# A change to a kernel

A Trainium2 kernel in raw Bass. Each change is traced through the code before it is run; then its result is given, and at the end why.

## The inputs

From the reference program:

~~~python
kernel_name = 'mk_dlrm_tower_d1_rec_r8_3bea3f'
~~~

The reference program's inputs, by name, type and shape:

~~~text
r_dense_features: float32 [2048, 128]
ids: int32 [2048, 26]
tbl_0: float32 [12500, 128]
tbl_1: float32 [125000, 128]
tbl_2: float32 [1250, 128]
tbl_3: float32 [12500, 128]
tbl_4: float32 [12500, 128]
tbl_5: float32 [12500, 128]
tbl_6: float32 [1250, 128]
tbl_7: float32 [12500, 128]
tbl_8: float32 [1250, 128]
tbl_9: float32 [12500, 128]
tbl_10: float32 [1000, 128]
tbl_11: float32 [1250, 128]
tbl_12: float32 [12500, 128]
tbl_13: float32 [1250, 128]
tbl_14: float32 [1000, 128]
tbl_15: float32 [1250, 128]
tbl_16: float32 [12500, 128]
tbl_17: float32 [1000, 128]
tbl_18: float32 [1000, 128]
tbl_19: float32 [1000, 128]
tbl_20: float32 [1000, 128]
tbl_21: float32 [1250, 128]
tbl_22: float32 [1250, 128]
tbl_23: float32 [1250, 128]
tbl_24: float32 [1000, 128]
tbl_25: float32 [1000, 128]
W_top1: float32 [607, 512]
b_top1: float32 [512]
W_top2: float32 [512, 256]
b_top2: float32 [256]
W_top3: float32 [256, 1]
~~~

## The kernel

This version passes the check below.

~~~python
import numpy as np
import concourse.bass as bass
import concourse.mybir as mybir
from contextlib import ExitStack
FP32 = mybir.dt.float32
FP32R = mybir.dt.float32r
INT32 = mybir.dt.int32
UINT32 = mybir.dt.uint32
ALU = mybir.AluOpType
ACT = mybir.ActivationFunctionType
BATCH, D = 2048, 128
TABLE_ROWS = [12500, 125000, 1250, 12500, 12500, 12500, 1250, 12500, 1250, 12500, 1000, 1250, 12500,
              1250, 1000, 1250, 12500, 1000, 1000, 1000, 1000, 1250, 1250, 1250, 1000, 1000]
N_TABLES = len(TABLE_ROWS)
HID1, HID2 = 512, 256
ONEHOT_ROWS = 1000
ONEHOT = [f for f in range(N_TABLES) if TABLE_ROWS[f] == ONEHOT_ROWS][:7]
GATHERED = [f for f in range(N_TABLES) if f not in ONEHOT]
NO, NG = len(ONEHOT), len(GATHERED)
F = 1 + N_TABLES
ORDER = [0] + [1 + f for f in GATHERED] + [1 + f for f in ONEHOT]
TILE = 128
TILES = BATCH // TILE
SC = 4
SUPERS = TILES // SC
SCB = SC * TILE
S4 = 4
GRP = TILE // S4
KROWS = 125
KT = ONEHOT_ROWS // KROWS
HALF = F // 2
JEXT = F + HALF
PI = 9
NP3 = F // PI
PAIRS = PI * HALF
TRF = 4
NTR = -(-NG // TRF)
GPB = 4
NGR = GRP // GPB
RING = 4
def dlrm_tower(nc, dense_t, idx_rows, ids_onehot, tables, w_dense, w_pairs, b1, w2, b2, w3, out):
    ctx = ExitStack()
    with ctx:
        def sb(name, shape, dt=FP32):
            return ctx.enter_context(nc.sbuf_tensor(name, shape, dt))
        def ps(name, shape):
            return ctx.enter_context(nc.psum_tensor(name, shape, FP32))
        def sem(name):
            return ctx.enter_context(nc.semaphore(name))
        rows = sb("rows", [128, SC, NG, D])
        idx_all = sb("idx_all", [128, TILES * NG], INT32)
        idx = sb("idx", [128, SC, NG], INT32)
        feat = sb("feat", [128, 2, GRP, S4, F])
        picked = sb("picked", [128, NO, SCB])
        tab_hi = sb("tab_hi", [KROWS, NO, KT, D], FP32R)
        tab_lo = sb("tab_lo", [KROWS, NO, KT, D], FP32R)
        ids_bc = sb("ids_bc", [KROWS, NO, SCB], INT32)
        onehot = sb("onehot", [KROWS, RING, SCB], FP32R)
        row_int = sb("row_int", [KROWS, KT], INT32)
        row_no = sb("row_no", [KROWS, KT])
        gram = sb("gram", [S4 * F, S4 * F, GRP])
        pairs = sb("pairs", [PAIRS, 2, NP3, TILE])
        dense = sb("dense", [128, BATCH])
        wd = feat[:, 1].rearrange("p g s f -> p (g s f)")[:, 0:2 * HID1].rearrange("p (h n) -> p h n", h=2)
        wds = sb("wds", [128, HID1])
        wp = sb("wp", [PAIRS, NP3, HID1])
        w2s = sb("w2s", [128, HID1 // 128, HID2])
        w3s = sb("w3s", [128, HID2 // 128])
        b1s = sb("b1s", [128, HID1 // 128])
        b2s = sb("b2s", [128, HID2 // 128])
        h1 = sb("h1", [128, HID1 // 128, TILE])
        h2 = sb("h2", [128, HID2 // 128, TILE])
        y = sb("y", [1, BATCH])
        ident = sb("ident", [128, 128])
        scratch = [nc.dram_tensor(f"gram_scratch{p}", [S4, (F + 1) * JEXT * GRP], FP32, kind="Internal").ap()
                   for p in range(2)]
        ps_tr = ps("ps_tr", [128, 2, 512])
        ps_gr = ps("ps_gr", [128, 2, 512])
        ps_oh = ps("ps_oh", [128, 2, 512])
        ps_l1 = ps("ps_l1", [128, 512])
        ps_l2 = ps("ps_l2", [128, 512])
        idx_in = sem("idx_in")
        tile_begun = sem("tile_begun")
        idx_set = sem("idx_set")
        rows_in = [sem(f"rows_in{t}") for t in range(SC)]
        tab_in = [sem(f"tab_in{n}") for n in range(4)]
        tab_h = sem("tab_h")
        tab_l = sem("tab_l")
        ids_in = sem("ids_in")
        w_in = sem("w_in")
        dense_in = sem("dense_in")
        rowno_i = sem("rowno_i")
        rowno_f = sem("rowno_f")
        ident0 = sem("ident0")
        ident1 = sem("ident1")
        wds_ok = sem("wds_ok")
        oh_set = sem("oh_set")
        oh_used = sem("oh_used")
        pick_sb = sem("pick_sb")
        tr_ps = sem("tr_ps")
        tr_sb = [sem("tr_sb_act"), sem("tr_sb_dve")]
        side = sem("side")
        gr_ps = sem("gr_ps")
        gr_sb = [sem("gr_sb_act"), sem("gr_sb_dve")]
        scr_in = sem("scr_in")
        pairs_in = [sem("pairs_in0"), sem("pairs_in1")]
        l1_ps = sem("l1_ps")
        l1_sb = sem("l1_sb")
        l2_ps = sem("l2_ps")
        l2_sb = sem("l2_sb")
        l3_ps = sem("l3_ps")
        y_sb = sem("y_sb")
        y_out = sem("y_out")
        W_IN = 16 * 6
        SCRW = 16 * 2 * S4
        PRW = 16 * NP3 * S4
        def fills(par, n):
            return (n + 1 - par) // 2
        def tr_copy(t, j):
            n = min(TRF, NG - TRF * j)
            f0 = 1 + TRF * j
            return (feat[:, t % 2, :, :, f0:f0 + n].rearrange("d g s f -> d f s g"),
                    ps_tr[:, (NTR * t + j) % 2, 0:n * TILE].rearrange("d (f s g) -> d f s g", f=n, s=S4))
        def gr_copy(q):
            return (gram[:, :, GPB * q:GPB * q + GPB],
                    ps_gr[0:S4 * F, q % 2, 0:GPB * S4 * F].rearrange("p (g c) -> p c g", g=GPB))
        block = ctx.enter_context(nc.Block())
        @block.sync
        def _(sp):
            def load_ids(k):
                sp.dma_start(ids_bc[:], ids_onehot[:, bass.ds(k * SCB, SCB)].unsqueeze(0)
                             .to_broadcast([KROWS, NO, SCB])).then_inc(ids_in, 16)
            sp.dma_start(idx_all[:], idx_rows).then_inc(idx_in, 16)
            load_ids(0)
            for n in range(NO):
                if n >= 4:
                    sp.wait_ge(tab_l, n - 3)
                sp.dma_start(rows[0:KROWS, 2 + n % 2, 8 * (n // 2 % 2):8 * (n // 2 % 2) + 8, :],
                             tables[ONEHOT[n]].rearrange("(p k) d -> p k d", k=KT)).then_inc(tab_in[n % 4], 16)
            sp.dma_start(dense[:], dense_t).then_inc(dense_in, 16)
            def superchunk(k, first, last):
                for t in range(SC):
                    tile = SC * k + t
                    n_gram = sp.compute_val(NGR // 2 * (tile + 1))
                    n_back = sp.compute_val(PRW * (2 * k + t // 2))
                    n_scratch = sp.compute_val(SCRW * (tile + 1))
                    n_layer1 = None if first and t < 2 else sp.compute_val(tile - 1)
                    if t == SC - 1 and not last:
                        sp.wait_ge(oh_set, NO * KT * (k + 1))
                        load_ids(k + 1)
                    sp.wait_ge(gr_sb[0], n_gram)
                    sp.wait_ge(gr_sb[1], n_gram)
                    if not (first and t < 2):
                        sp.wait_ge(l1_ps, n_layer1)
                        sp.wait_ge(pairs_in[t % 2], n_back)
                    for s in range(S4):
                        block_s = gram[F * s:F * s + F, F * s:F * s + F, :]
                        to = scratch[t % 2][s, 0:F * JEXT * GRP].rearrange("(i j g) -> i j g", i=F, j=JEXT)
                        sp.dma_start(to[:, 0:F, :], block_s).then_inc(scr_in, 16)
                        sp.dma_start(to[F - HALF:F, F:JEXT, :],
                                     gram[F * s + F - HALF:F * s + F, F * s:F * s + HALF, :]).then_inc(scr_in, 16)
                    sp.wait_ge(scr_in, n_scratch)
                    for a in range(NP3):
                        for s in range(S4):
                            at = (a * PI * (JEXT + 1) + 1) * GRP
                            skew = scratch[t % 2][s, at:at + PI * (JEXT + 1) * GRP].rearrange(
                                "(i k g) -> i k g", i=PI, k=JEXT + 1)[:, 0:HALF, :]
                            sp.dma_start(pairs[:, t % 2, a, GRP * s:GRP * s + GRP], skew).then_inc(pairs_in[t % 2], 16)
            superchunk(0, True, False)
            with sp.Fori(1, SUPERS - 1) as k:
                superchunk(k, False, False)
            superchunk(SUPERS - 1, False, True)
            sp.wait_ge(y_sb, TILES)
            sp.dma_start(out.rearrange("b o -> o b"), y[:]).then_inc(y_out, 16)
            sp.wait_ge(y_out, 16)
        @block.gpsimd
        def _(pool):
            def superchunk(k, first):
                for t in range(SC):
                    tile = SC * k + t
                    if not first:
                        pool.wait_ge(tr_ps, NTR * (tile - SC + 1))
                    nc.gpsimd.tensor_copy(idx[:, t, :], idx_all[:, bass.ds(tile * NG, NG)]).then_inc(idx_set, 1)
                    pool.wait_ge(idx_set, tile + 1)
                    pool.sem_inc(tile_begun, 1)
                    if first and t == 2:
                        pool.wait_ge(tab_l, NO)
                    for n, f in enumerate(GATHERED):
                        pool.indirect_dma_start(
                            out=rows[:, t, n, :], out_offset=None, in_=tables[f],
                            in_offset=bass.IndirectOffsetOnAxis(ap=idx[:, t, n:n + 1].bitcast(UINT32), axis=0),
                        ).then_inc(rows_in[t], 16)
            nc.gpsimd.iota(row_int[:], pattern=[[1, KT]], base=0, channel_multiplier=KT).then_inc(rowno_i, 1)
            nc.gpsimd.memset(ident[:], 0.0).then_inc(ident0, 1)
            pool.wait_ge(ident0, 1)
            nc.gpsimd.affine_select(out=ident[:], in_=ident[:], compare_op=ALU.not_equal, fill=1.0, base=0,
                                    pattern=[[-1, 128]], channel_multiplier=1).then_inc(ident1, 1)
            pool.wait_ge(idx_in, 16)
            superchunk(0, True)
            with pool.Fori(1, SUPERS) as k:
                superchunk(k, False)
        @block.scalar
        def _(act):
            act.dma_start(wd, w_dense.rearrange("(h p) n -> p h n", h=2)).then_inc(w_in, 16)
            act.dma_start(wp[:], w_pairs.rearrange("(a p) n -> p a n", a=NP3)).then_inc(w_in, 16)
            act.dma_start(w2s[:], w2.rearrange("(c p) n -> p c n", p=128)).then_inc(w_in, 16)
            with nc.allow_non_contiguous_dma(reason="a few columns"):
                act.dma_start(w3s[:], w3.rearrange("(c p) o -> p (c o)", p=128)).then_inc(w_in, 16)
                act.dma_start(b1s[:], b1.rearrange("(c p) -> p c", p=128)).then_inc(w_in, 16)
                act.dma_start(b2s[:], b2.rearrange("(c p) -> p c", p=128)).then_inc(w_in, 16)
            for n in range(NO):
                act.wait_ge(tab_in[n % 4], 16 * (n // 4 + 1))
                act.copy(tab_hi[:, n], rows[0:KROWS, 2 + n % 2, 8 * (n // 2 % 2):8 * (n // 2 % 2) + 8, :]).then_inc(tab_h, 1)
            act.wait_ge(w_in, W_IN)
            def pick_out(k, first):
                for n in range(NO):
                    act.wait_ge(oh_used, KT * (NO * k + n + 1))
                    if n == 0 and not first:
                        act.wait_ge(side, 2 * SC * k)
                    act.copy(picked[:, n, :], ps_oh[:, n % 2, :]).then_inc(pick_sb, 1)
            def relu1(tile):
                for c in range(HID1 // 128):
                    if c == 0:
                        act.wait_ge(l1_ps, tile + 1)
                    act.activation(h1[:, c, :], ps_l1[:, c * TILE:(c + 1) * TILE], ACT.Relu,
                                   bias=b1s[:, c:c + 1]).then_inc(l1_sb, 1)
            def superchunk(k, first):
                pick_out(k, first)
                for t in range(SC):
                    tile = SC * k + t
                    if first and t == 1:
                        act.wait_ge(wds_ok, 1)
                    for j in range(NTR):
                        if (NTR * t + j) % 2 == 0:
                            if j < 2 and not (first and t < 2):
                                act.wait_ge(gr_ps, NGR * (tile - 1))
                            act.wait_ge(tr_ps, NTR * tile + j + 1)
                            act.copy(*tr_copy(t, j)).then_inc(tr_sb[0], 1)
                    for q in range(0, NGR, 2):
                        if q == 0:
                            act.wait_ge(scr_in, SCRW * tile)
                        act.wait_ge(gr_ps, NGR * tile + q + 1)
                        act.copy(*gr_copy(q)).then_inc(gr_sb[0], 1)
                        if q == NGR - 4 and not (first and t < 2):
                            relu1(tile - 2)
            superchunk(0, True)
            with act.Fori(1, SUPERS) as k:
                superchunk(k, False)
            relu1(TILES - 2)
            relu1(TILES - 1)
        @block.vector
        def _(dve):
            dve.wait_ge(rowno_i, 1)
            nc.vector.tensor_copy(row_no[:], row_int[:]).then_inc(rowno_f, 1)
            dve.wait_ge(rowno_f, 1)
            for n in range(NO):
                dve.wait_ge(tab_h, n + 1)
                nc.vector.tensor_tensor(tab_lo[:, n], rows[0:KROWS, 2 + n % 2, 8 * (n // 2 % 2):8 * (n // 2 % 2) + 8, :],
                                        tab_hi[:, n].bitcast(FP32), ALU.subtract).then_inc(tab_l, 1)
            def make_onehots(k, first):
                dve.wait_ge(ids_in, 16 * (k + 1))
                for n in range(NO):
                    for kt in range(KT):
                        m = n * KT + kt
                        if not (first and m < RING):
                            dve.wait_ge(oh_used, NO * KT * k + m + 1 - RING)
                        nc.vector.tensor_scalar(onehot[:, m % RING, :], ids_bc[:, n, :], row_no[:, kt:kt + 1], None,
                                                ALU.is_equal).then_inc(oh_set, 1)
            def relu2(tile):
                for c in range(HID2 // 128):
                    if c == 0:
                        dve.wait_ge(l2_ps, tile + 1)
                    nc.vector.tensor_scalar(h2[:, c, :], ps_l2[:, c * TILE:(c + 1) * TILE], b2s[:, c:c + 1], 0.0,
                                            ALU.add, ALU.max).then_inc(l2_sb, 1)
            def take_y(tile):
                dve.wait_ge(l3_ps, tile + 1)
                nc.vector.tensor_copy(y[:, bass.ds(tile * TILE, TILE)],
                                      ps_l2[0:1, HID2:HID2 + TILE]).then_inc(y_sb, 1)
            def superchunk(k, first):
                make_onehots(k, first)
                if first:
                    dve.wait_ge(w_in, W_IN)
                    nc.vector.tensor_tensor(wds[:], wd[:, 0], wd[:, 1], ALU.add).then_inc(wds_ok, 1)
                    dve.wait_ge(dense_in, 16)
                for t in range(SC):
                    tile = SC * k + t
                    if not (first and t < 2):
                        dve.wait_ge(gr_ps, NGR * (tile - 1))
                    nc.vector.tensor_copy(feat[:, t % 2, :, :, 0].rearrange("d g s -> d s g"),
                                          dense[:, bass.ds(tile * TILE, TILE)].rearrange("d (s g) -> d s g", s=S4)
                                          ).then_inc(side, 1)
                    if t == 0:
                        dve.wait_ge(pick_sb, NO * (k + 1))
                    nc.vector.tensor_copy(feat[:, t % 2, :, :, 1 + NG:F].rearrange("d g s f -> d f s g"),
                                          picked[:, :, t * TILE:(t + 1) * TILE].rearrange("d f (s g) -> d f s g", s=S4)
                                          ).then_inc(side, 1)
                    for j in range(NTR):
                        if (NTR * t + j) % 2 == 1:
                            dve.wait_ge(tr_ps, NTR * tile + j + 1)
                            nc.vector.tensor_copy(*tr_copy(t, j)).then_inc(tr_sb[1], 1)
                    for q in range(1, NGR, 2):
                        if q == 1:
                            dve.wait_ge(scr_in, SCRW * tile)
                        if q == NGR - 1 and not (first and t < 2):
                            relu2(tile - 2)
                        dve.wait_ge(gr_ps, NGR * tile + q + 1)
                        nc.vector.tensor_copy(*gr_copy(q)).then_inc(gr_sb[1], 1)
                    if not (first and t < 2):
                        take_y(tile - 2)
            superchunk(0, True)
            with dve.Fori(1, SUPERS) as k:
                superchunk(k, False)
            for tile in range(TILES - 2, TILES):
                relu2(tile)
                take_y(tile)
        @block.tensor
        def _(pe):
            def pick(k, first):
                for n in range(NO):
                    if first and n < 2:
                        pass
                    elif n < 2:
                        pe.wait_ge(pick_sb, NO * k)
                    else:
                        pe.wait_ge(pick_sb, NO * k + n - 1)
                    if first:
                        pe.wait_ge(tab_l, n + 1)
                    for kt in range(KT):
                        m = n * KT + kt
                        pe.wait_ge(oh_set, NO * KT * k + m + 1)
                        pe.matmul(ps_oh[:, n % 2, :], tab_hi[:, n, kt, :], onehot[:, m % RING, :],
                                  start=(kt == 0), stop=False)
                        last = pe.matmul(ps_oh[:, n % 2, :], tab_lo[:, n, kt, :], onehot[:, m % RING, :],
                                         start=False, stop=(kt == KT - 1))
                        last.then_inc(oh_used, 1)
            def layer1(tile, par, n_par):
                pe.wait_ge(pairs_in[par], PRW * n_par)
                for c in range(HID1 // 128):
                    cols = slice(c * 128, (c + 1) * 128)
                    to = ps_l1[:, cols]
                    pe.matmul(to, wds[:, cols], dense[:, bass.ds(tile * TILE, TILE)], start=True, stop=False)
                    for a in range(NP3):
                        last = pe.matmul(to, wp[:, a, cols], pairs[:, par, a, :], start=False, stop=(a == NP3 - 1))
                last.then_inc(l1_ps, 1)
            def layer2(tile):
                pe.wait_ge(l1_sb, HID1 // 128 * (tile + 1))
                for m in range(HID2 // 128):
                    for c in range(HID1 // 128):
                        last = pe.matmul(ps_l2[:, m * TILE:(m + 1) * TILE], w2s[:, c, m * 128:(m + 1) * 128], h1[:, c, :],
                                         start=(c == 0), stop=(c == HID1 // 128 - 1))
                last.then_inc(l2_ps, 1)
            def layer3(tile):
                pe.wait_ge(l2_sb, HID2 // 128 * (tile + 1))
                for m in range(HID2 // 128):
                    last = pe.matmul(ps_l2[0:1, HID2:HID2 + TILE], w3s[:, m:m + 1], h2[:, m, :],
                                     start=(m == 0), stop=(m == HID2 // 128 - 1))
                last.then_inc(l3_ps, 1)
            def superchunk(k, first):
                pick(k, first)
                for t in range(SC):
                    tile = SC * k + t
                    mlp = not (first and t < 2)
                    pe.wait_ge(rows_in[t], 16 * NG * (k + 1))
                    for j in range(NTR):
                        n = NTR * t + j
                        if not (first and n < 2):
                            pe.wait_ge(tr_sb[n % 2], (NTR * SC // 2) * k + fills(n % 2, n))
                        for i in range(min(TRF, NG - TRF * j)):
                            last = pe.transpose(ps_tr[:, n % 2, i * TILE:(i + 1) * TILE],
                                                rows[:, t, TRF * j + i, :], ident[:])
                        last.then_inc(tr_ps, 1)
                    done = NTR * (t + 1)
                    pe.wait_ge(tr_sb[0], (NTR * SC // 2) * k + fills(0, done))
                    pe.wait_ge(tr_sb[1], (NTR * SC // 2) * k + fills(1, done))
                    pe.wait_ge(side, 2 * (tile + 1))
                    for q in range(NGR):
                        if not (first and t == 0 and q < 2):
                            pe.wait_ge(gr_sb[q % 2], NGR // 2 * tile + q // 2)
                        for i in range(GPB):
                            g = q * GPB + i
                            four = feat[:, t % 2, g].rearrange("d s f -> d (s f)")
                            last = pe.matmul(ps_gr[0:S4 * F, q % 2, i * S4 * F:(i + 1) * S4 * F], four, four,
                                             start=True, stop=True)
                        last.then_inc(gr_ps, 1)
                        if mlp and q == NGR - 3:
                            if first and t == 2:
                                pe.wait_ge(w_in, W_IN)
                                pe.wait_ge(wds_ok, 1)
                            else:
                                pe.wait_ge(l1_sb, HID1 // 128 * (tile - 2))
                            layer1(tile - 2, t % 2, 2 * k + t // 2)
                        if mlp and q == NGR - 2:
                            if not (first and t == 2):
                                pe.wait_ge(y_sb, tile - 2)
                            layer2(tile - 2)
                        if mlp and q == NGR - 1:
                            layer3(tile - 2)
            pe.wait_ge(ident1, 1)
            superchunk(0, True)
            with pe.Fori(1, SUPERS) as k:
                superchunk(k, False)
            for tile in range(TILES - 2, TILES):
                pe.wait_ge(l1_sb, HID1 // 128 * tile)
                layer1(tile, tile % 2, tile // 2 + 1)
                pe.wait_ge(y_sb, tile)
                layer2(tile)
                layer3(tile)
def kernel(**inputs):
    import concourse.bacc as bacc
    from concourse.bass_utils import run_bass_kernel_spmd
    a = {n: np.asarray(v) for n, v in inputs.items()}
    pair_row = np.zeros((F, F), np.int64)
    i0, i1 = np.triu_indices(F, k=1)
    pair_row[i0, i1] = D + np.arange(len(i0))
    order = []
    for i in range(F):
        for k in range(1, HALF + 1):
            i_ref, j_ref = ORDER[i], ORDER[(i + k) % F]
            order.append(pair_row[min(i_ref, j_ref), max(i_ref, j_ref)])
    w1 = a["W_top1"]
    n_pairs = len(order)
    arrays = {
        "dense_t": a["r_dense_features"].T,
        "idx_rows": a["ids"][:, GATHERED].reshape(TILES, TILE, NG).transpose(1, 0, 2).reshape(TILE, TILES * NG),
        "ids_onehot": a["ids"][:, ONEHOT].T,
        "w_dense": np.concatenate([w1[:D], w1[D + n_pairs:]]),
        "w_pairs": w1[np.array(order)],
        "b1": a["b_top1"], "w2": a["W_top2"], "b2": a["b_top2"], "w3": a["W_top3"],
    }
    arrays.update({f"tbl_{f}": a[f"tbl_{f}"] for f in range(N_TABLES)})
    arrays = {n: np.ascontiguousarray(v) for n, v in arrays.items()}
    nc = bacc.Bacc("TRN2", target_bir_lowering=False, num_devices=1)
    ap = {n: nc.dram_tensor(n, v.shape, mybir.dt.from_np(v.dtype), kind="ExternalInput").ap() for n, v in arrays.items()}
    out = nc.dram_tensor("y_out", (BATCH, 1), FP32, kind="ExternalOutput").ap()
    dlrm_tower(nc, ap["dense_t"], ap["idx_rows"], ap["ids_onehot"], [ap[f"tbl_{f}"] for f in range(N_TABLES)],
               ap["w_dense"], ap["w_pairs"], ap["b1"], ap["w2"], ap["b2"], ap["w3"], out)
    r = run_bass_kernel_spmd(nc, [arrays], core_ids=[0])
    return r.results[0]["y_out"]
~~~

## The check

Each version is built for the chip and then run in the instruction-level simulator with its race detector on. The run must end, and the outputs must be finite and agree with the reference within bounds. A version can fail by a data race, a semaphore race, a deadlock, NaN or inf, wrong values, a read of memory that it has not written, or a refusal by the build. The simulator fills memory that was never written with NaN and refuses most reads of bytes that still belong to an earlier tile.

## Change 1, to the kernel above

~~~diff
--- before.py
+++ after.py
@@ -35,9 +35,12 @@
 PAIRS = PI * HALF
 TRF = 4
 NTR = -(-NG // TRF)
+Q_L1, Q_L2, Q_L3 = 3, 5, 7
 GPB = 4
 NGR = GRP // GPB
 RING = 4
+BATCH_OH = RING // 2
+BATCHES = KT // BATCH_OH
 def dlrm_tower(nc, dense_t, idx_rows, ids_onehot, tables, w_dense, w_pairs, b1, w2, b2, w3, out):
     ctx = ExitStack()
     with ctx:
@@ -146,7 +149,7 @@
                     n_scratch = sp.compute_val(SCRW * (tile + 1))
                     n_layer1 = None if first and t < 2 else sp.compute_val(tile - 1)
                     if t == SC - 1 and not last:
-                        sp.wait_ge(oh_set, NO * KT * (k + 1))
+                        sp.wait_ge(oh_set, BATCHES * NO * (k + 1))
                         load_ids(k + 1)
                     sp.wait_ge(gr_sb[0], n_gram)
                     sp.wait_ge(gr_sb[1], n_gram)
@@ -201,6 +204,9 @@
                 superchunk(k, False)
         @block.scalar
         def _(act):
+            for n in range(NO):
+                act.wait_ge(tab_in[n % 4], 16 * (n // 4 + 1))
+                act.copy(tab_hi[:, n], rows[0:KROWS, 2 + n % 2, 8 * (n // 2 % 2):8 * (n // 2 % 2) + 8, :]).then_inc(tab_h, 1)
             act.dma_start(wd, w_dense.rearrange("(h p) n -> p h n", h=2)).then_inc(w_in, 16)
             act.dma_start(wp[:], w_pairs.rearrange("(a p) n -> p a n", a=NP3)).then_inc(w_in, 16)
             act.dma_start(w2s[:], w2.rearrange("(c p) n -> p c n", p=128)).then_inc(w_in, 16)
@@ -208,16 +214,18 @@
                 act.dma_start(w3s[:], w3.rearrange("(c p) o -> p (c o)", p=128)).then_inc(w_in, 16)
                 act.dma_start(b1s[:], b1.rearrange("(c p) -> p c", p=128)).then_inc(w_in, 16)
                 act.dma_start(b2s[:], b2.rearrange("(c p) -> p c", p=128)).then_inc(w_in, 16)
-            for n in range(NO):
-                act.wait_ge(tab_in[n % 4], 16 * (n // 4 + 1))
-                act.copy(tab_hi[:, n], rows[0:KROWS, 2 + n % 2, 8 * (n // 2 % 2):8 * (n // 2 % 2) + 8, :]).then_inc(tab_h, 1)
             act.wait_ge(w_in, W_IN)
-            def pick_out(k, first):
-                for n in range(NO):
-                    act.wait_ge(oh_used, KT * (NO * k + n + 1))
-                    if n == 0 and not first:
-                        act.wait_ge(side, 2 * SC * k)
-                    act.copy(picked[:, n, :], ps_oh[:, n % 2, :]).then_inc(pick_sb, 1)
+            def pick_out(k, first, n):
+                act.wait_ge(oh_used, BATCHES * (NO * k + n + 1))
+                if n == 0 and not first:
+                    act.wait_ge(side, 2 * SC * k)
+                act.copy(picked[:, n, :], ps_oh[:, n % 2, :]).then_inc(pick_sb, 1)
+            def transposed(k, first, t, j):
+                if (NTR * t + j) % 2 == 0:
+                    if j < 2 and not (first and t < 2):
+                        act.wait_ge(gr_ps, NGR * (SC * k + t - 1))
+                    act.wait_ge(tr_ps, NTR * (SC * k + t) + j + 1)
+                    act.copy(*tr_copy(t, j)).then_inc(tr_sb[0], 1)
             def relu1(tile):
                 for c in range(HID1 // 128):
                     if c == 0:
@@ -225,23 +233,25 @@
                     act.activation(h1[:, c, :], ps_l1[:, c * TILE:(c + 1) * TILE], ACT.Relu,
                                    bias=b1s[:, c:c + 1]).then_inc(l1_sb, 1)
             def superchunk(k, first):
-                pick_out(k, first)
+                for n in range(NO):
+                    pick_out(k, first, n)
+                    if not first and n >= NO - NTR:
+                        transposed(k, first, 0, n - (NO - NTR))
+                if first:
+                    for j in range(NTR):
+                        transposed(k, first, 0, j)
+                    act.wait_ge(wds_ok, 1)
                 for t in range(SC):
                     tile = SC * k + t
-                    if first and t == 1:
-                        act.wait_ge(wds_ok, 1)
-                    for j in range(NTR):
-                        if (NTR * t + j) % 2 == 0:
-                            if j < 2 and not (first and t < 2):
-                                act.wait_ge(gr_ps, NGR * (tile - 1))
-                            act.wait_ge(tr_ps, NTR * tile + j + 1)
-                            act.copy(*tr_copy(t, j)).then_inc(tr_sb[0], 1)
-                    for q in range(0, NGR, 2):
-                        if q == 0:
-                            act.wait_ge(scr_in, SCRW * tile)
-                        act.wait_ge(gr_ps, NGR * tile + q + 1)
-                        act.copy(*gr_copy(q)).then_inc(gr_sb[0], 1)
-                        if q == NGR - 4 and not (first and t < 2):
+                    for q in range(NGR):
+                        if q % 2 == 0:
+                            if q == 0 and not (first and t == 0):
+                                act.wait_ge(scr_in, SCRW * tile)
+                            act.wait_ge(gr_ps, NGR * tile + q + 1)
+                            act.copy(*gr_copy(q)).then_inc(gr_sb[0], 1)
+                        if t < SC - 1 and q < NTR:
+                            transposed(k, first, t + 1, q)
+                        if q == Q_L1 and not (first and t < 2):
                             relu1(tile - 2)
             superchunk(0, True)
             with act.Fori(1, SUPERS) as k:
@@ -253,19 +263,20 @@
             dve.wait_ge(rowno_i, 1)
             nc.vector.tensor_copy(row_no[:], row_int[:]).then_inc(rowno_f, 1)
             dve.wait_ge(rowno_f, 1)
-            for n in range(NO):
+            def split_table(n):
                 dve.wait_ge(tab_h, n + 1)
                 nc.vector.tensor_tensor(tab_lo[:, n], rows[0:KROWS, 2 + n % 2, 8 * (n // 2 % 2):8 * (n // 2 % 2) + 8, :],
                                         tab_hi[:, n].bitcast(FP32), ALU.subtract).then_inc(tab_l, 1)
-            def make_onehots(k, first):
-                dve.wait_ge(ids_in, 16 * (k + 1))
-                for n in range(NO):
-                    for kt in range(KT):
-                        m = n * KT + kt
-                        if not (first and m < RING):
-                            dve.wait_ge(oh_used, NO * KT * k + m + 1 - RING)
-                        nc.vector.tensor_scalar(onehot[:, m % RING, :], ids_bc[:, n, :], row_no[:, kt:kt + 1], None,
-                                                ALU.is_equal).then_inc(oh_set, 1)
+            def make_onehots(k, first, n):
+                for h in range(BATCHES):
+                    m = n * BATCHES + h
+                    if not (first and m < 2):
+                        dve.wait_ge(oh_used, NO * BATCHES * k + m - 1)
+                    for i in range(BATCH_OH):
+                        kt = h * BATCH_OH + i
+                        last = nc.vector.tensor_scalar(onehot[:, kt % RING, :], ids_bc[:, n, :],
+                                                       row_no[:, kt:kt + 1], None, ALU.is_equal)
+                    last.then_inc(oh_set, 1)
             def relu2(tile):
                 for c in range(HID2 // 128):
                     if c == 0:
@@ -276,35 +287,52 @@
                 dve.wait_ge(l3_ps, tile + 1)
                 nc.vector.tensor_copy(y[:, bass.ds(tile * TILE, TILE)],
                                       ps_l2[0:1, HID2:HID2 + TILE]).then_inc(y_sb, 1)
+            def side_features(k, first, t):
+                if not (first and t < 2):
+                    dve.wait_ge(gr_ps, NGR * (SC * k + t - 1))
+                nc.vector.tensor_copy(feat[:, t % 2, :, :, 0].rearrange("d g s -> d s g"),
+                                      dense[:, bass.ds((SC * k + t) * TILE, TILE)].rearrange("d (s g) -> d s g", s=S4)
+                                      ).then_inc(side, 1)
+                if t == 0:
+                    dve.wait_ge(pick_sb, NO * (k + 1))
+                nc.vector.tensor_copy(feat[:, t % 2, :, :, 1 + NG:F].rearrange("d g s f -> d f s g"),
+                                      picked[:, :, t * TILE:(t + 1) * TILE].rearrange("d f (s g) -> d f s g", s=S4)
+                                      ).then_inc(side, 1)
+            def transposed(k, first, t, j):
+                if (NTR * t + j) % 2 == 1:
+                    if j < 2 and not (first and t < 2):
+                        dve.wait_ge(gr_ps, NGR * (SC * k + t - 1))
+                    dve.wait_ge(tr_ps, NTR * (SC * k + t) + j + 1)
+                    nc.vector.tensor_copy(*tr_copy(t, j)).then_inc(tr_sb[1], 1)
             def superchunk(k, first):
-                make_onehots(k, first)
+                dve.wait_ge(ids_in, 16 * (k + 1))
+                for n in range(NO):
+                    if first:
+                        split_table(n)
+                    make_onehots(k, first, n)
+                    if not first and n >= NO - NTR:
+                        transposed(k, first, 0, n - (NO - NTR))
                 if first:
                     dve.wait_ge(w_in, W_IN)
                     nc.vector.tensor_tensor(wds[:], wd[:, 0], wd[:, 1], ALU.add).then_inc(wds_ok, 1)
+                    for j in range(NTR):
+                        transposed(k, first, 0, j)
                     dve.wait_ge(dense_in, 16)
+                side_features(k, first, 0)
                 for t in range(SC):
                     tile = SC * k + t
-                    if not (first and t < 2):
-                        dve.wait_ge(gr_ps, NGR * (tile - 1))
-                    nc.vector.tensor_copy(feat[:, t % 2, :, :, 0].rearrange("d g s -> d s g"),
-                                          dense[:, bass.ds(tile * TILE, TILE)].rearrange("d (s g) -> d s g", s=S4)
-                                          ).then_inc(side, 1)
-                    if t == 0:
-                        dve.wait_ge(pick_sb, NO * (k + 1))
-                    nc.vector.tensor_copy(feat[:, t % 2, :, :, 1 + NG:F].rearrange("d g s f -> d f s g"),
-                                          picked[:, :, t * TILE:(t + 1) * TILE].rearrange("d f (s g) -> d f s g", s=S4)
-                                          ).then_inc(side, 1)
-                    for j in range(NTR):
-                        if (NTR * t + j) % 2 == 1:
-                            dve.wait_ge(tr_ps, NTR * tile + j + 1)
-                            nc.vector.tensor_copy(*tr_copy(t, j)).then_inc(tr_sb[1], 1)
-                    for q in range(1, NGR, 2):
-                        if q == 1:
-                            dve.wait_ge(scr_in, SCRW * tile)
-                        if q == NGR - 1 and not (first and t < 2):
+                    if t < SC - 1:
+                        side_features(k, first, t + 1)
+                    for q in range(NGR):
+                        if q % 2 == 1:
+                            if q == 1 and not (first and t == 0):
+                                dve.wait_ge(scr_in, SCRW * tile)
+                            dve.wait_ge(gr_ps, NGR * tile + q + 1)
+                            nc.vector.tensor_copy(*gr_copy(q)).then_inc(gr_sb[1], 1)
+                        if t < SC - 1 and q < NTR:
+                            transposed(k, first, t + 1, q)
+                        if q == Q_L2 and not (first and t < 2):
                             relu2(tile - 2)
-                        dve.wait_ge(gr_ps, NGR * tile + q + 1)
-                        nc.vector.tensor_copy(*gr_copy(q)).then_inc(gr_sb[1], 1)
                     if not (first and t < 2):
                         take_y(tile - 2)
             superchunk(0, True)
@@ -315,24 +343,45 @@
                 take_y(tile)
         @block.tensor
         def _(pe):
-            def pick(k, first):
-                for n in range(NO):
-                    if first and n < 2:
-                        pass
-                    elif n < 2:
-                        pe.wait_ge(pick_sb, NO * k)
-                    else:
-                        pe.wait_ge(pick_sb, NO * k + n - 1)
-                    if first:
-                        pe.wait_ge(tab_l, n + 1)
-                    for kt in range(KT):
-                        m = n * KT + kt
-                        pe.wait_ge(oh_set, NO * KT * k + m + 1)
-                        pe.matmul(ps_oh[:, n % 2, :], tab_hi[:, n, kt, :], onehot[:, m % RING, :],
+            def pick(k, first, n):
+                if n >= 2:
+                    pe.wait_ge(pick_sb, NO * k + n - 1)
+                elif not first:
+                    pe.wait_ge(pick_sb, NO * k)
+                if first:
+                    pe.wait_ge(tab_l, n + 1)
+                for h in range(BATCHES):
+                    pe.wait_ge(oh_set, BATCHES * (NO * k + n) + h + 1)
+                    for i in range(BATCH_OH):
+                        kt = h * BATCH_OH + i
+                        pe.matmul(ps_oh[:, n % 2, :], tab_hi[:, n, kt, :], onehot[:, kt % RING, :],
                                   start=(kt == 0), stop=False)
-                        last = pe.matmul(ps_oh[:, n % 2, :], tab_lo[:, n, kt, :], onehot[:, m % RING, :],
+                        last = pe.matmul(ps_oh[:, n % 2, :], tab_lo[:, n, kt, :], onehot[:, kt % RING, :],
                                          start=False, stop=(kt == KT - 1))
-                        last.then_inc(oh_used, 1)
+                    last.then_inc(oh_used, 1)
+            def transposes(k, first, t, j):
+                if j == 0:
+                    pe.wait_ge(rows_in[t], 16 * NG * (k + 1))
+                n = NTR * t + j
+                if not (first and n < 2):
+                    pe.wait_ge(tr_sb[n % 2], (NTR * SC // 2) * k + fills(n % 2, n))
+                for i in range(min(TRF, NG - TRF * j)):
+                    last = pe.transpose(ps_tr[:, n % 2, i * TILE:(i + 1) * TILE], rows[:, t, TRF * j + i, :], ident[:])
+                last.then_inc(tr_ps, 1)
+            def interactions(k, first, t, q):
+                tile = SC * k + t
+                if q == 0:
+                    done = NTR * (t + 1)
+                    pe.wait_ge(tr_sb[0], (NTR * SC // 2) * k + fills(0, done))
+                    pe.wait_ge(tr_sb[1], (NTR * SC // 2) * k + fills(1, done))
+                    pe.wait_ge(side, 2 * (tile + 1))
+                if not (first and t == 0 and q < 2):
+                    pe.wait_ge(gr_sb[q % 2], NGR // 2 * tile + q // 2)
+                for i in range(GPB):
+                    four = feat[:, t % 2, q * GPB + i].rearrange("d s f -> d (s f)")
+                    last = pe.matmul(ps_gr[0:S4 * F, q % 2, i * S4 * F:(i + 1) * S4 * F], four, four,
+                                     start=True, stop=True)
+                last.then_inc(gr_ps, 1)
             def layer1(tile, par, n_par):
                 pe.wait_ge(pairs_in[par], PRW * n_par)
                 for c in range(HID1 // 128):
@@ -356,44 +405,32 @@
                                      start=(m == 0), stop=(m == HID2 // 128 - 1))
                 last.then_inc(l3_ps, 1)
             def superchunk(k, first):
-                pick(k, first)
+                for n in range(NO):
+                    pick(k, first, n)
+                    if not first and n >= NO - NTR:
+                        transposes(k, first, 0, n - (NO - NTR))
+                if first:
+                    for j in range(NTR):
+                        transposes(k, first, 0, j)
                 for t in range(SC):
                     tile = SC * k + t
                     mlp = not (first and t < 2)
-                    pe.wait_ge(rows_in[t], 16 * NG * (k + 1))
-                    for j in range(NTR):
-                        n = NTR * t + j
-                        if not (first and n < 2):
-                            pe.wait_ge(tr_sb[n % 2], (NTR * SC // 2) * k + fills(n % 2, n))
-                        for i in range(min(TRF, NG - TRF * j)):
-                            last = pe.transpose(ps_tr[:, n % 2, i * TILE:(i + 1) * TILE],
-                                                rows[:, t, TRF * j + i, :], ident[:])
-                        last.then_inc(tr_ps, 1)
-                    done = NTR * (t + 1)
-                    pe.wait_ge(tr_sb[0], (NTR * SC // 2) * k + fills(0, done))
-                    pe.wait_ge(tr_sb[1], (NTR * SC // 2) * k + fills(1, done))
-                    pe.wait_ge(side, 2 * (tile + 1))
                     for q in range(NGR):
-                        if not (first and t == 0 and q < 2):
-                            pe.wait_ge(gr_sb[q % 2], NGR // 2 * tile + q // 2)
-                        for i in range(GPB):
-                            g = q * GPB + i
-                            four = feat[:, t % 2, g].rearrange("d s f -> d (s f)")
-                            last = pe.matmul(ps_gr[0:S4 * F, q % 2, i * S4 * F:(i + 1) * S4 * F], four, four,
-                                             start=True, stop=True)
-                        last.then_inc(gr_ps, 1)
-                        if mlp and q == NGR - 3:
+                        interactions(k, first, t, q)
+                        if t < SC - 1 and q < NTR:
+                            transposes(k, first, t + 1, q)
+                        if mlp and q == Q_L1:
                             if first and t == 2:
                                 pe.wait_ge(w_in, W_IN)
                                 pe.wait_ge(wds_ok, 1)
                             else:
                                 pe.wait_ge(l1_sb, HID1 // 128 * (tile - 2))
                             layer1(tile - 2, t % 2, 2 * k + t // 2)
-                        if mlp and q == NGR - 2:
+                        if mlp and q == Q_L2:
                             if not (first and t == 2):
                                 pe.wait_ge(y_sb, tile - 2)
                             layer2(tile - 2)
-                        if mlp and q == NGR - 1:
+                        if mlp and q == Q_L3:
                             layer3(tile - 2)
             pe.wait_ge(ident1, 1)
             superchunk(0, True)
~~~

### Trace

1. Hunks in order.
 - Constants: Q_L1, Q_L2, Q_L3 = 3, 5, 7; BATCH_OH = 2; BATCHES = 4.
 - SP: the `ids_bc` reload threshold counts batches.
 - ACT: `tab_hi` copies go ahead of the weight DMAs; `pick_out` and `transposed` become single steps; the `ps_tr` copies of tile t+1 are interleaved with the `ps_gr` copies of tile t; `relu1` moves to q = 3.
 - DVE: `split_table` is interleaved with `make_onehots`; `oh_set` rises once per two one-hots; `side_features` and `transposed` run one tile ahead; `relu2` moves to q = 5.
 - PE: pick, transposes and interactions become steps; transposes run one tile ahead; layers 1, 2, 3 sit after q = 3, 5, 7.

2. Constants: eight tables have 1000 rows and seven are taken, so NO = 7, NG = 19, F = 27, NTR = 5, NGR = 8, KT = 8. No buffer is added, so space is unchanged.

3. One-hot ring. Batch m writes slots 0,1 when h is even and 2,3 when odd. Four batches per table keep the parity across tables and superchunks. Can a batch overwrite a live slot? DVE waits `oh_used >= 28k + m - 1`, so batches up to m-2 are consumed. For k=0, m=2 that is 1, batch 0. For k=1, m=0 it is 27, which covers global batch 26 in the same slots. At m=27 it is 28k+26. PE waits `BATCHES * (NO * k + n) + h + 1`, which is 1 for the first batch, 28 for the last of k=0 and 29 for the next.

4. Only the second one-hot of a batch increments `oh_set`. Is the first complete by then? The Trainium skill's vector page has the flush between DVE ops as a start gap, not a visibility fence to a following op on DVE. The reader here is PE, behind the second op's completion increment, and the skill's PSUM page calls the VectorE queue strict FIFO. The second op writes a whole 512-column tile after the first began and passed through the same pipe, so its completion follows the first's. A detector that demanded an increment on every DVE write would object; nothing in the code asks for that. A small residue remains.

5. `ids_bc`: SP waits `oh_set >= 28(k+1)`, every batch of superchunk k. DVE waits `ids_in >= 16(k+1)` before the first read. Closed.

6. Startup as a cycle hunt. SP's table DMA 6 needs `tab_l >= 3`, so `split_table(2)`, which now follows `make_onehots(1)`. That needs `oh_used >= 6` at m=7, so PE pick(1) through its second batch. PE picks 0 and 1 need no `pick_sb`; they wait for `tab_l` 1 and 2 and, before each batch, for its `oh_set`. So DMA 6 is issued. PE pick(2) needs `pick_sb >= 1`, and ACT reaches pick_out(0) after copy 6 and `w_in` 96. Copy 6 needs DMA 6, already free; the weight DMAs are issued by ACT just before its wait. No cycle.

7. Staging slots in `rows` have period 4. DMA 4 waits `tab_l >= 1`, which follows ACT copy 0 and subtraction 0. `tab_in[0]` has been seen at 16 before its second DMA is issued. Pool's gather for t = 2 still waits `tab_l >= 7`, and `split_table(6)` needs nothing from those gathers.

8. `wd` aliases `feat[:, 1]`. Who writes there first? ACT's tile-1 transposed copies come after `act.wait_ge(wds_ok, 1)`, placed before the t loop; the tile-0 copies ahead of it touch `feat[:, 0]` only. DVE's `side_features(0, first, 1)` and its tile-1 copies follow the `wds` add in DVE order and come behind DVE's wait `tr_ps >= 4` for its j=3 copy of tile 0; PE raises `tr_ps` to 4 only after its wait `tr_sb[1] >= 1`, and that increment is on DVE's j=1 copy, issued after the add. The `w_in` wait precedes each engine's part.

9. `feat` one tile ahead. Writing tile T+1 into parity (T+1)%2 needs tile T-1's Gram done. The wait is `gr_ps >= NGR * (T+1-1)` = 8T, all groups through T-1. Per tile the j<2 pair has one even and one odd fill, so ACT and DVE each meet the wait: t=0 gives ACT j=0, DVE j=1; t=1 gives DVE j=0, ACT j=1. The DVE wait was added for this. The side copies have the same wait.

10. `ps_tr`: fill n waits `tr_sb[n % 2] >= 10k + fills(n % 2, n)`. n=2 gives 1, n=3 gives 1, n=19 gives 9; k=1, n=0 gives 10. Each is every previous fill of that bank. Gram group q=0 still waits both `tr_sb` totals and `side >= 2(tile+1)`, before tile t+1's transposes are issued.

11. Later superchunk head, k=1. PE: pick(2), transposes(0,0), pick(3), transposes(0,1), pick(4). pick(4) needs `pick_sb >= 10`, ACT's pick_out(2), which precedes ACT's transposed copy. transposes(0,2) needs ACT's j=0 copy, placed right after pick_out(2); j=3 needs DVE's j=1, after onehots(3); j=4 needs ACT's j=2, after pick_out(4). All lie behind PE work already done. `picked` is overwritten only after `side >= 8k`; a `ps_oh` bank is refilled only after `pick_sb` covers its last reader.

12. Middle tile, T=6. PE after q=3: transposes(t+1,3) if any, layer1(4). ACT has copied q=0 and q=2 and reaches relu1(4) at q=3. PE q=4 needs only those copies. After q=5, layer2(4) waits `l1_sb` 20, given by relu1(4), and `y_sb >= 4`, given by take_y(3) in the previous tile. DVE copies q=5 before relu2(4), so PE q=7 is not held. layer3(4) waits `l2_sb` 10, from relu2(4); DVE then copies q=7 and takes y. No cross wait closes.

13. MLP buffers at the new points. `ps_l1` waits `l1_sb >= 4(tile-2)`. `h1` is rewritten after layer1(tile-2), issued behind layer2(tile-3). `h2` likewise sits behind layer3(tile-3). `ps_l2` has the `y_sb` and `l2_sb` waits, so PE never writes its bank during a DVE read.

14. SP and `gram`. ACT q=0 and DVE q=1 wait `scr_in >= 128 * tile`; only tile 0 is exempt, where nothing was stored. SP tile T waits `l1_ps >= T-1`, produced after q=3 of T, which needs pairs of T-2, already begun. Tile 2: layer1(0) waits `pairs_in[0] >= PRW`, from SP tile 0. No cycle.

15. Tail: tile 15 ends with no lookahead since t = 3. PE waits `l1_sb >= 56` and `y_sb >= 14`, met by relu1(13) and take_y(13); relu1(14), relu1(15) and DVE's last loop follow as PE signals.

16. Every count agrees, and the interleaving closes no cycle. The riskiest new access is PE's read of the first one-hot of a pair, covered only by the second's increment `last.then_inc(oh_set, 1)` in DVE order. Next is ACT's early write over `wd`, closed by `act.wait_ge(wds_ok, 1)`. The forecast is a pass.

Verdict before the run: it passes the check (chance of passing: 85 in 100).

### Result

The version passed the check.

## Why change 1 passed

A near version deadlocked:

~~~text
DeadlockException: Deadlock detected!
simulate(): machine quiescent with 13 timeline(s) still parked — deadlock:
  Core 0: SP waits for DVE, DVE waits for SP.
  The program has branches, so an instruction said to be still to come may never run.
  Core 0: SP is stuck at I-137 (DMACopy, kernel.py:134): oh_set (Sem121) is 28 and must be >= 56. DVE I-1504 (TensorScalarPtr, kernel.py:277) would add 1, but comes 2 instructions after I-3214, where DVE is stuck; 27 more instructions would add to it.
[cut]
~~~

From that version to this one:

~~~diff
--- before.py
+++ after.py
@@ -150,5 +150,5 @@
                     n_layer1 = None if first and t < 2 else sp.compute_val(tile - 1)
                     if t == SC - 1 and not last:
-                        sp.wait_ge(oh_set, NO * KT * (k + 1))
+                        sp.wait_ge(oh_set, BATCHES * NO * (k + 1))
                         load_ids(k + 1)
                     sp.wait_ge(gr_sb[0], n_gram)
~~~

The change makes `oh_set` rise once per pair of one-hots: `last.then_inc(oh_set, 1)` stands after the inner `for i in range(BATCH_OH)` loop. A superchunk therefore adds NO * BATCHES = 7 * 4 = 28, where it used to add 7 * 8 = 56. Every waiter must use the new unit. PE does, with `BATCHES * (NO * k + n) + h + 1`, and SP does, with `sp.wait_ge(oh_set, BATCHES * NO * (k + 1))`.

SP's line is the easiest to miss, because it sits in another engine's block. The near version kept `NO * KT * (k + 1)`, which is 56 at k = 0. Its message reads `oh_set (Sem121) is 28 and must be >= 56`: all 28 increments of superchunk 0 had arrived. The missing 28 belong to superchunk 1, matching the message's 1 plus 27 more. DVE is likely parked at `dve.wait_ge(ids_in, 16 * (k + 1))` with k = 1, needing 32, which only `load_ids(k + 1)` behind SP's wait can give. The message says the two engines wait on each other but does not print what I-3214 waits for.

The deciding rule comes from the code: a threshold must be reachable from increments that do not themselves depend on the wait. At 28 the threshold is met once the last one-hot of superchunk 0 is done, which is also when `ids_bc` is free to be overwritten.

The trace in hindsight. Step 5 decided it: SP waits for 28(k+1), and step 3's recount gives exactly 28 batches per superchunk, so the reload of `ids_bc` is both reachable and late enough. The near run confirms 28 as the full count of superchunk 0. Step 4 left a doubt about the first one-hot of each pair having no increment of its own; the run settles that the simulator and its race detector accept it, and settles nothing about the chip. Step 16 ranked that read as riskiest, while the fault shown by the near run lay in SP's threshold, which step 5 had closed in a line.

To carry over. When a change makes a semaphore rise once per batch instead of once per instruction, recount its total per loop trip and compare it with every waiter's threshold on every engine, including one that only guards the reload of an input buffer.
